# A change to a kernel

A Trainium2 kernel in raw Bass. Each change is traced through the code before it is run; then its result is given, and at the end why.

## The inputs

From the reference program:

~~~python
kernel_name = 'mk_seq_postln_d2_jaxref_r8_558f04'
~~~

The reference program's inputs, by name, type and shape:

~~~text
L0_attn_hidden_states: float32 [4, 512, 512]
L0_attn_Wq: float32 [512, 512]
L0_attn_Wk: float32 [128, 512]
L0_attn_Wv: float32 [128, 512]
L0_attn_Wo: float32 [512, 512]
L0_ffn_gate_qweight: int32 [64, 1376]
L0_ffn_gate_scales: float16 [4, 1376]
L0_ffn_gate_zeros: int32 [4, 172]
L0_ffn_up_qweight: int32 [64, 1376]
L0_ffn_up_scales: float16 [4, 1376]
L0_ffn_up_zeros: int32 [4, 172]
L0_ffn_down_qweight: int32 [172, 512]
L0_ffn_down_scales: float16 [11, 512]
L0_ffn_down_zeros: int32 [11, 64]
L1_attn_w_down: float32 [128, 512]
L1_attn_b_down: float32 [128]
L1_attn_w_up: float32 [512, 128]
L1_attn_b_up: float32 [512]
L1_attn_gate1: float32 []
L1_attn_hy_in_w: float32 [552, 128]
L1_attn_hy_conv_w: float32 [288, 1, 7]
L1_attn_hy_conv_b: float32 [288]
L1_attn_hy_dt_bias: float32 [4]
L1_attn_hy_A_log: float32 [4]
L1_attn_hy_D: float32 [4]
L1_attn_hy_fcD_w: float32 [4, 256]
L1_attn_hy_norm_w: float32 [256]
L1_attn_hy_out_w: float32 [128, 256]
L1_ffn_gate_w: int32 [512, 1792]
L1_ffn_gate_z: int32 [4, 1792]
L1_ffn_gate_s: float32 [4, 1792]
L1_ffn_up_w: int32 [512, 1792]
L1_ffn_up_z: int32 [4, 1792]
L1_ffn_up_s: float32 [4, 1792]
L1_ffn_down_w: int32 [1792, 512]
L1_ffn_down_z: int32 [14, 512]
L1_ffn_down_s: float32 [14, 512]
~~~

## The kernel

This version passes the check below. Parts that the changes do not touch are left out, as marked.

~~~python
from contextlib import ExitStack
import numpy as np
import concourse.bass as bass
from concourse import mybir
F32 = mybir.dt.float32
F16 = mybir.dt.float16
BF16 = mybir.dt.bfloat16
I32 = mybir.dt.int32
ACT = mybir.ActivationFunctionType
ALU = mybir.AluOpType
AX = mybir.AxisListType.X
P = 128
NB, S, D = 4, 512, 512
NI = S // P
NT = NB * NI
KD = D // P
NH, NKV, HD = 32, 8, 16
NREP = NH // NKV
QKV = (NH + 2 * NKV) * HD
QK = (NH + NKV) * HD
VW = 34
W_SCALE = 256.0
INTER0, INTER1 = 1376, 1792
PACK = 8
DM, DIN, DST, NHY = 128, 256, 16, 4
CONV = DIN + 2 * DST
PROJ = 2 * DIN + 2 * DST + 2 * NHY
MASKED = -1e30
EPS = 1e-5
def bcast(ap, axis, n):
    shape = list(ap.shape)
    shape.insert(axis, n)
    return ap.unsqueeze(axis).broadcast_to(shape)
class Own:
    def __init__(self, eng, sem):
        self.eng, self.sem, self.base, self.n = eng, sem, 0, 0
    def did(self, ins):
        ins.then_inc(self.sem, 1)
        self.n += 1
        return self.base + self.n
    def wait(self, mark):
        self.eng.wait_ge(self.sem, mark)
    def link(self, ins):
        self.wait(self.did(ins))
    def enter(self, i, per):
        self.start, self.per = self.base + self.n, per
        self.base, self.n = self.start + i * per, 0
    def leave(self, times):
        assert self.n == self.per, f"steps of the loop's body: {self.n}, not {self.per}"
        self.base, self.n = self.start + times * self.per, 0
class Ffn:
    def __init__(self, inter):
        self.inter = inter
        self.tiles = [(f * P, min(P, inter - f * P)) for f in range(-(-inter // P))]
        self.n = len(self.tiles)
def units_of_batch():
    out = []
    for i in range(NI):
        w = (i + 1) * P
        g = 512 // w
        out += [(i, w, h, g) for h in range(0, NH, g)]
    return out
NLD1 = 16
DVE_LOOP = 131
POOL_LOOP = 44
DVE_FFN1 = 16
UNITS = units_of_batch()
NU = len(UNITS)
OG = 8
NOG = NH // OG
LAST = {i: max(n for n, u in enumerate(UNITS) if u[0] == i) for i in range(NI)}
OG_END = {}
for _n, (_i, _w, _h, _g) in enumerate(UNITS):
    if (_h + _g) % OG == 0:
        OG_END[_n] = _i * NOG + (_h + _g) // OG - 1
F0 = Ffn(INTER0)
NGU = 2 * F0.n
H2 = S // 2
GU_AT = {1 + 8 * n // 3: n for n in range(NGU)}
DOWN0 = 2 + max(GU_AT) + 2
DP = 5
DOWN_AT = {DOWN0 + (DP + 1) * i + k: (i, k) for i in range(NI) for k in range(DP)}
Y_AT = {DOWN0 + (DP + 1) * i + DP: i for i in range(NI)}
FTR_AT = {DOWN0 + 8 + 5 * i: i for i in range(NI - 1)}
UEND = NU + 17
W1C = 448
CHG = [(k, c) for k in "gu" for c in range(0, INTER1, W1C)]
# ... lines 88 to 90 left out
def build(nc, A):
    ctx = ExitStack()
    sems = {}
    def sem(name):
        if name not in sems:
            sems[name] = ctx.enter_context(nc.semaphore(name))
        return sems[name]
    def allocator(stack):
        return lambda name, shape, dt=F32: stack.enter_context(nc.sbuf_tensor(name, shape, dt))
    f0, f1 = Ffn(INTER0), Ffn(INTER1)
    with ctx:
        sb = allocator(ctx)
        ps = ctx.enter_context(nc.psum_tensor("ps", [P, 8, 512], F32))
# ... lines 104 to 108 left out
        L = ExitStack()
        lb = allocator(L)
        w0 = {k: [lb(f"w0{k}{p}", [P, KD, INTER0] if k in "gu" else [P, f0.n, D], F16) for p in "hl"] for k in "gud"}
# ... lines 112 to 117 left out
        V = lb("V", [P, NI, NKV, VW], F16)
        Pe = lb("Pe", [P, 2, 512])
        pth = lb("pth", [P, 3, 512], F16)
        ptl = lb("ptl", [P, 3, 512], F16)
        nmax = lb("nmax", [P, 4, 4])
# ... lines 123 to 136 left out
        LI = ExitStack()
        li = allocator(LI)
        int0 = [li(f"int0{p}", [P, f0.n, S], F16) for p in "hl"]
# ... lines 140 to 146 left out
        HW = INTER0 // 2
        LS = ExitStack()
# ... lines 149 to 158 left out
        sg = lb("sg", [P, 2, H2])
        prod = lb("prod", [P, 2, H2])
        y16 = lb("y16", [P, 2, D], F16)
# ... lines 162 to 167 left out
        xh = lb("xh", [P, KD, S], F16)
        xl = lb("xl", [P, KD, S], F16)
        L.close()
        C = ExitStack()
        cb = allocator(C)
        w1 = {k: [cb(f"w1{k}{p}", [P, KD, INTER1] if k in "gu" else [P, f1.n, D], F16) for p in "hl"] for k in "gud"}
        CH = ExitStack()
# ... lines 175 to 186 left out
        CX = ExitStack()
# ... lines 188 to 194 left out
        CI = ExitStack()
# ... lines 196 to 215 left out
        CB = cb("CB", [P, NI, 16])
        Rf = cb("Rf", [P, NI, 3, 3, NHY])
        Sb = cb("Sb", [P, NI, 3, 3, NHY])
        M = cb("M", [P, NI, NB, NB, NHY])
# ... lines 220 to 233 left out
        zs_dram = {k: nc.dram_tensor(f"zs_{k}", [16, INTER0], F16, kind="Internal").ap() for k in "gud"}
        x2_dram = nc.dram_tensor("x2_dram", [NT, P, D], F32, kind="Internal").ap()
        w1_dram = {k: [nc.dram_tensor(f"w1_{k}{p}", [KD, P, INTER1] if k in "gu" else [f1.n, P, D], F16, kind="Internal").ap() for p in "hl"]
# ... lines 237 to 243 left out
        def w1_chunk(b, c):
            if c < len(CHG):
                k, c0 = CHG[c]
                return k, b, slice(c0, c0 + W1C), W1C
            return "d", ND1 * b + c - len(CHG), slice(0, D), D
        def one(ap, g, cols):
            return ap[bass.ds(g, 1), :, cols].rearrange("o p n -> (o p) n")
        NC1 = NC1R * NB + f1.n - ND1 * NB
        def ffn0_bank(b, n):
            return 7 if b is not None else 6 + n % 2
        def rows0(k, g):
            return min(P, INTER0 - g * P) if k == "d" else P
        t1 = yy[:, :, :].rearrange("p a b -> p (a b)")[:, 0:3 * CONV].rearrange("p (l c) -> p l c", l=3)
# ... lines 257 to 262 left out
        def xs_b(st, m):
            return bcast(xc[:, st, m, 0:DIN].rearrange("p (h c) -> p h c", h=NHY), 1, NB)
        def m_b(st, m):
            return bcast(M[:, st, :, m, :], 3, DIN // NHY)
        def w1_load(sp, c, k, g, cols, n):
            sp.wait_ge(sem("w1_lo"), c)
            sp.dma_start(vq[:, 0:n].bitcast(I32), one(w1_rows[k], g, cols)).then_inc(sem("ld_w1c"), 16)
            sp.dma_start(vz[:, 0:n], A[f"z1{k}"][bass.ds(g, 1), cols].rearrange("o n -> (o n)").partition_broadcast(P)).then_inc(sem("ld_w1c"), 16)
            sp.dma_start(vs[:, 0:n], A[f"s1{k}"][bass.ds(g, 1), cols].rearrange("o n -> (o n)").partition_broadcast(P)).then_inc(sem("ld_w1c"), 16)
        def w1_store(sp, c, k, g, cols, n):
            sp.wait_ge(sem("w1_lo"), c + 1)
            sp.dma_start(one(w1_dram[k][0], g, cols), vh[:, 0:n]).then_inc(sem("st_w1"), 16)
            sp.dma_start(one(w1_dram[k][1], g, cols), vl[:, 0:n]).then_inc(sem("st_w1"), 16)
        def sp_round(sp, b, more):
            for c in range(NC1R + 1):
                if c < NC1R:
                    w1_load(sp, NC1R * b + c, *w1_chunk(b, c))
                if c:
                    w1_store(sp, NC1R * b + c - 1, *w1_chunk(b, c - 1))
            if more:
                sp.wait_ge(sem("x1_sum"), NI * b + NI)
                sp.dma_start(xin[:, :, :], x_rows[bass.ds(b + 1, 1)].rearrange("o p i d -> (o p) i d")).then_inc(sem("ld_x"), 16)
        @block.sync
        def _(sp):
            sp.dma_start(shift[:, :], A["shift"]).then_inc(sem("ld_shift"), 16)
# ... lines 288 to 300 left out
            for c, (k, g, c0, n) in enumerate(CH0):
# ... lines 302 to 307 left out
                sp.dma_start(pk[0:r, c % 2, 0:n], src).then_inc(sem(f"ld_pk{c % 2}"), 16)
                sp.dma_start(zb[0:r, c % 2, 0:n], zs_dram[k][g, c0:c0 + n].partition_broadcast(r)).then_inc(sem(f"ld_pk{c % 2}"), 16)
                sp.dma_start(w0[k][1][0:r, g, c0:c0 + n], A[f"s0{k}"][g, c0:c0 + n].partition_broadcast(r)).then_inc(sem(f"ld_pk{c % 2}"), 16)
            sp.wait_ge(sem("w0_ready"), 1)
            sp_round(sp, 0, True)
# ... lines 313 to 363 left out
        def ffn_pool(pool, b, f, s, prod_, inter):
            for j, (_, n) in enumerate(f.tiles):
                pool.wait_ge(sem(s + "_hi"), f.n * b + j + 1)
                pool.tensor_tensor(inter[1][0:n, j, :], prod_[0:n, j % 2, :], inter[0][0:n, j, :], ALU.subtract).then_inc(sem(s + "_lo"), 1)
        def w1_prep(pool, own, c, n):
            pool.wait_ge(sem("ld_w1c"), 48 * (c + 1))
            q, z, hi, lo = (t[:, 0:n] for t in (vq, vz, vh, vl))
            own.link(pool.tensor_tensor(q.bitcast(I32), q.bitcast(I32), z, ALU.subtract))
            pool.sem_inc(sem("w1_i"), 1)
            own.link(pool.tensor_scalar(q, q.bitcast(I32), W_SCALE, 0.0, ALU.mult, ALU.add))
            own.link(pool.tensor_tensor(q, q, vs[:, 0:n], ALU.mult))
            pool.sem_inc(sem("w1_i"), 1)
            pool.wait_ge(sem("st_w1"), 32 * c)
            pool.sem_inc(sem("w1_i"), 1)
            own.link(pool.tensor_scalar(hi, q, 1.0, 0.0, ALU.mult, ALU.add))
            pool.tensor_tensor(lo, q, hi, ALU.subtract).then_inc(sem("w1_lo"), 1)
        def round_pool(pool, own, b, f):
            if b is not None and f is not None:
# ... lines 382 to 385 left out
            for u in range(UEND):
# ... lines 387 to 392 left out
                            pool.wait_ge(sem("ve1"), NI * b + i + 1)
                            pool.tensor_tensor(rstd[:, i % 2:i % 2 + 1], ve[:, i % 2:i % 2 + 1], neghalf[:, 0:1], ALU.pow).then_inc(sem("rstd1"), 1)
                if f is not None:
                    if u - 2 in GU_AT:
                        n = GU_AT[u - 2]
                        j, half = divmod(n, 2)
                        r, cols = f0.tiles[j][1], slice(half * H2, half * H2 + H2)
                        pool.wait_ge(sem("f0_hi"), NGU * f + n + 1)
                        pool.tensor_tensor(int0[1][0:r, j, cols], prod[0:r, n % 2, :], int0[0][0:r, j, cols], ALU.subtract).then_inc(sem("f0_lo"), 1)
                    if u - 1 in Y_AT:
                        i = Y_AT[u - 1]
# ... lines 404 to 407 left out
        def layer1_pool(pool):
# ... lines 409 to 411 left out
            for p in range(2):
# ... lines 413 to 417 left out
                for st in range(NI):
# ... lines 419 to 421 left out
                    v = rs[:, st, :]
                    pool.tensor_scalar(v, ss[:, st, :], 1.0 / DIN, EPS, ALU.mult, ALU.add).then_inc(sem("h_ve"), 1)
                    pool.wait_ge(sem("h_ve"), NI * p + st + 1)
                    pool.tensor_tensor(v, v, neghalf[:, :], ALU.pow).then_inc(sem("h_rs"), 1)
# ... lines 426 to 434 left out
        def _(pool):
            own = Own(pool, sem("own_pool"))
            own.did(pool.memset(identf[:, :], 0.0))
            own.did(pool.memset(identh[:, :], 0.0))
            own.did(pool.memset(identb[:, :], 0.0))
            own.link(pool.memset(mask[:, :], 0.0))
            for t in (identf, identh, identb):
                own.did(pool.affine_select(out=t[:, :], in_=t[:, :], compare_op=ALU.not_equal, fill=1.0, base=0,
                                           pattern=[[-1, P]], channel_multiplier=1))
            own.did(pool.affine_select(out=mask[:, :], in_=mask[:, :], compare_op=ALU.is_ge, fill=MASKED, base=0,
                                       pattern=[[-1, P]], channel_multiplier=1))
            own.did(pool.memset(neghalf[:, :], -0.5))
            own.did(pool.memset(V[:, :, :, 2 * HD + 1:VW], 0.0))
            own.did(pool.memset(stk[:, :, :, :, :, :], 0.0))
            own.link(pool.memset(V[:, :, :, 2 * HD:2 * HD + 1], 1.0))
            pool.sem_inc(sem("consts"), 1)
            for c, (k, g, c0, n) in enumerate(CH0):
                r = rows0(k, g)
                hi, lo = (w0[k][p][0:r, g, c0:c0 + n] for p in (0, 1))
                pool.wait_ge(sem("deq_d"), c + 1)
                own.link(pool.tensor_tensor(wv[0:r, 0:n], hi, lo, ALU.mult))
                own.link(pool.tensor_scalar(hi, wv[0:r, 0:n], 1.0, 0.0, ALU.mult, ALU.add))
                own.link(pool.tensor_tensor(lo, wv[0:r, 0:n], hi, ALU.subtract))
            pool.sem_inc(sem("w0_ready"), 1)
            round_pool(pool, own, 0, None)
            with pool.Fori(0, NB - 1) as f:
                own.enter(f, POOL_LOOP)
                round_pool(pool, own, f + 1, f)
                own.leave(NB - 1)
            for g in range(ND1 * NB, f1.n):
                w1_prep(pool, own, NC1R * NB + g - ND1 * NB, D)
            round_pool(pool, own, None, NB - 1)
            pool.sem_inc(sem("loop_pool"), 1)
            layer1_pool(pool)
        def stage_act(act, b, i):
# ... lines 470 to 479 left out
            for gi in (0, 2):
                act.wait_ge(sem("str"), 4 * NI * b + 4 * i + gi + 1)
                dst = (qT if gi < 2 else kT)[:, 0:8, i * P:(i + 1) * P]
                act.activation(dst, ps[:, 4, :].bitcast(F16).rearrange("p (a n) -> p a n", a=8), ACT.Copy).then_inc(sem("ste_act"), 1)
        def ffn_act(act, b, f, s, sg_, prod_, inter):
            for j in range(f.n + 1):
                if j < f.n:
                    n = f.tiles[j][1]
                    act.wait_ge(sem(s + "_gu"), f.n * b + j + 1)
                    if j >= 2:
                        act.wait_ge(sem(s + "_prod"), f.n * b + j - 1)
                    act.activation(sg_[0:n, j % 2, :], ps[0:n, j % 2, :], ACT.Silu, scale=1.0 / W_SCALE).then_inc(sem(s + "_sg"), 1)
                if j >= 1:
                    n = f.tiles[j - 1][1]
                    act.wait_ge(sem(s + "_prod"), f.n * b + j)
                    act.activation(inter[0][0:n, j - 1, :], prod_[0:n, (j - 1) % 2, :], ACT.Copy).then_inc(sem(s + "_hi"), 1)
        def projections_act(act, b):
            for i in range(NI):
                act.wait_ge(sem("xtr"), NI * b + i + 1)
                if i >= 2:
                    act.wait_ge(sem("proj"), NI * b + i - 1)
                act.activation(xT[:, i % 2, :, :].rearrange("p k n -> p (k n)"), ps[:, 6 + i % 2, :], ACT.Copy).then_inc(sem("xte"), 1)
                if i >= 1:
                    stage_act(act, b, i - 1)
            stage_act(act, b, NI - 1)
        def ffn0_input_act(act, b, i):
            act.wait_ge(sem("ftr"), NI * b + i + 1)
            act.activation(xh[:, :, i * P:(i + 1) * P], ps[:, 6, :].rearrange("p (k n) -> p k n", k=KD), ACT.Copy).then_inc(sem("fxh"), 1)
        def round_act(act, b, f):
            if b is not None:
                projections_act(act, b)
            for u in range(UEND):
                if b is not None:
                    if u < NU:
                        i, w, h0, g = UNITS[u]
                        act.wait_ge(sem("nmax"), NU * b + u + 1)
                        if u >= 2:
                            act.wait_ge(sem("ptr"), NU * b + u - 1)
                        for x in range(g):
                            ins = act.activation(Pe[:, u % 2, x * w:(x + 1) * w], ps[:, u % 2, x * w:(x + 1) * w], ACT.Exp,
                                                 bias=nmax[:, u % 4, x:x + 1])
                        ins.then_inc(sem("exp"), 1)
                    if 2 <= u <= NU + 1:
                        v = u - 2
                        i, w, h0, g = UNITS[v]
                        act.wait_ge(sem("ptr"), NU * b + v + 1)
                        if v >= 3:
                            act.wait_ge(sem("pv"), NU * b + v - 2)
                        act.activation(pth[:, v % 3, 0:g * w], ps[:, 2 + v % 2, 0:g * w], ACT.Copy).then_inc(sem("pth"), 1)
                    for i in range(NI):
                        if u == LAST[i] + 8:
                            act.wait_ge(sem("atr"), NI * b + i + 1)
                            act.activation(aT[:, :, :].rearrange("p k n -> p (k n)"), ps[:, 6, :], ACT.Copy).then_inc(sem("ate"), 1)
                    if u - 1 in FTR_AT:
                        ffn0_input_act(act, b, FTR_AT[u - 1])
                if f is not None:
                    if u - 1 in GU_AT:
                        n = GU_AT[u - 1]
                        r = f0.tiles[n // 2][1]
                        act.wait_ge(sem("f0_gu"), NGU * f + n + 1)
                        if n >= 2:
                            act.wait_ge(sem("f0_prod"), NGU * f + n - 1)
                        act.activation(sg[0:r, n % 2, :], ps[0:r, ffn0_bank(b, n), 0:H2], ACT.Tanh, scale=0.5 / W_SCALE).then_inc(sem("f0_sg"), 1)
                    if u - 2 in GU_AT:
                        n = GU_AT[u - 2]
                        j, half = divmod(n, 2)
                        r = f0.tiles[j][1]
                        act.wait_ge(sem("f0_prod"), NGU * f + n + 1)
                        act.activation(int0[0][0:r, j, half * H2:half * H2 + H2], prod[0:r, n % 2, :], ACT.Copy).then_inc(sem("f0_hi"), 1)
                    if u in Y_AT:
                        i = Y_AT[u]
                        act.wait_ge(sem("f0_down"), NI * f + i + 1)
                        if i >= 2:
                            act.wait_ge(sem("x2_sum"), NI * f + i - 1)
                        act.activation(y16[:, i % 2, :], ps[:, ffn0_bank(b, i), :], ACT.Copy, scale=1.0 / W_SCALE).then_inc(sem("y16"), 1)
            if b is not None:
                ffn0_input_act(act, b, NI - 1)
        def layer1_act(act):
            act.wait_ge(sem("loop_dve"), 1)
            act.wait_ge(sem("loop_pe"), 1)
            act.wait_ge(sem("loop_pool"), 1)
            act.wait_ge(sem("ld_w1"), 16 * NLD1)
            act.wait_ge(sem("alog"), 1)
            act.activation(A8[:, :], A8[:, :], ACT.Exp)
            act.activation(al[:, 1:2], al[:, 0:1], ACT.Exp, scale=-1.0).then_inc(sem("c_exp"), 1)
            for l in range(NB):
                for i in range(NI):
                    act.wait_ge(sem("c1_tr"), NI * l + i + 1)
                    if i == 0 and l:
                        act.wait_ge(sem("c1_dn"), l)
                    act.activation(xTb[:, :, i * P:(i + 1) * P], ps[:, i, :].rearrange("p (k n) -> p k n", k=KD), ACT.Copy).then_inc(sem("c1_te"), 1)
                act.wait_ge(sem("c1_dn"), l + 1)
                act.activation(xmid[:, l, :], ps[:, 4 + l % 2, :], ACT.Gelu, bias=bdn[:, 0:1]).then_inc(sem("xmid"), 1)
            for p in range(2):
                for st in range(NI):
                    act.wait_ge(sem("h_in"), NI * p + st + 1)
                    if st or p:
                        act.wait_ge(sem("h_taps"), NI * p + st)
                        act.wait_ge(sem("h_conv"), NI * p + st)
                    act.activation(zg[:, st, :, :], ps[:, 0:NB, 0:DIN], ACT.Silu)
                    act.activation(xraw[:, :, 0:DIN], ps[:, 0:NB, DIN:2 * DIN], ACT.Copy)
                    bc = ps[:, 4 + st % 2, 0:NB * 64].rearrange("p (l c) -> p l c", l=NB)
                    act.activation(dtr[:, NI * st:NI * st + NB, :], bc[:, :, 2 * DST:2 * DST + 2 * NHY], ACT.Copy)
                    act.activation(xraw[:, :, DIN:CONV], bc[:, :, 0:2 * DST], ACT.Copy).then_inc(sem("h_raw"), 1)
                    act.wait_ge(sem("h_conv"), NI * p + st + 1)
                    act.activation(xc[:, st, :, :], yc, ACT.Silu).then_inc(sem("h_x"), 1)
                act.wait_ge(sem("h_v"), p + 1)
                act.activation(sm["e"][:, :, :], sm["e"][:, :, :], ACT.Exp, scale=-1.0).then_inc(sem("h_e"), 1)
                act.wait_ge(sem("h_adt"), p + 1)
                act.activation(sm["da"][:, :, :], sm["da"][:, :, :], ACT.Exp).then_inc(sem("h_da"), 1)
                for st in range(NI):
                    act.wait_ge(sem("h_y"), NI * p + st + 1)
                    for l in range(NB):
                        ins = act.activation(ty[:, l, :], yy[:, l, :], ACT.Square, accum_out=ss[:, st, l:l + 1])
                    ins.then_inc(sem("h_ss"), 1)
                    act.wait_ge(sem("h_ytr"), NI * p + st + 1)
                    act.activation(yT[:, :, :], ps[:, 4:6, :], ACT.Copy).then_inc(sem("h_yT"), 1)
            for t in range(NT):
                act.wait_ge(sem("x3tr"), t + 1)
                act.activation(x3h[:, :, t * P:(t + 1) * P], ps[:, 4 + t % 2, :].rearrange("p (k n) -> p k n", k=KD), ACT.Copy).then_inc(sem("x3h"), 1)
            with act.Fori(0, NB) as b:
                ffn_act(act, b, f1, "f1", sg1, prod1, int1)
        @block.scalar
        def _(act):
            act.wait_ge(sem("consts"), 1)
            round_act(act, 0, None)
            with act.Fori(0, NB - 1) as f:
                round_act(act, f + 1, f)
            round_act(act, None, NB - 1)
            act.sem_inc(sem("loop_act"), 1)
            layer1_act(act)
        def layer_norm_1(dve, own, r, st, m, v, ready):
            own.link(dve.bn_stats(st[:, :], r))
            dve.sem_inc(sem("bn"), 1)
            own.link(dve.bn_aggr(m, st[:, :]))
            dve.tensor_scalar(v, m[:, 1:2], EPS, None, ALU.add).then_inc(ready, 1)
        def rope(dve, own, b, i):
            dve.wait_ge(sem("proj"), NI * b + i + 1)
            base = 2 * (i % 2)
            src = ps[:, base:base + 2, :].rearrange("p k n -> p (k n)")[:, 0:QK].rearrange("p (h c t) -> p h c t", h=NH + NKV, t=2)
            cs, sn = (t[:, i, :] for t in (costab, sintab))
            d_c = qk_c[:, :].rearrange("p (h c) -> p h c", h=NH + NKV)
            d_s = qk_s[:, :].rearrange("p (h c t) -> p h c t", h=NH + NKV, t=2)
            own.did(dve.tensor_tensor(d_c, src.rearrange("p h c t -> p h (c t)"), bcast(cs, 1, NH + NKV), ALU.mult))
            s2 = sn.rearrange("p (c t) -> p c t", t=2)
            own.did(dve.tensor_tensor(d_s[:, :, :, 0], src[:, :, :, 1], bcast(s2[:, :, 0], 1, NH + NKV), ALU.mult))
            own.link(dve.tensor_tensor(d_s[:, :, :, 1], src[:, :, :, 0], bcast(s2[:, :, 1], 1, NH + NKV), ALU.mult))
            dve.tensor_tensor(qk[:, i % 2, :], qk_c[:, :], qk_s[:, :], ALU.add).then_inc(sem("qk"), 1)
            dve.wait_ge(sem("st_hi"), NI * b + i + 1)
            q = qk[:, i % 2, 0:NH * HD].rearrange("p (h c) -> p h c", h=NH)
            k = qk[:, i % 2, NH * HD:QK].rearrange("p (h c) -> p h c", h=NKV)
            for c in (0, 2):
                own.did(dve.scalar_tensor_tensor(out=stq[:, :, c + 1, :], in0=q, scalar=HD ** -0.5, in1=stq[:, :, c, :], op0=ALU.mult, op1=ALU.subtract))
            for v in (0, 1):
                own.did(dve.tensor_tensor(stk[:, :, v, v, 2:4, :], bcast(k, 2, 2), stk[:, :, v, v, 0:2, :], ALU.subtract))
            vp = ps[:, base + 1, QK - 512:QKV - 512].rearrange("p (g c) -> p g c", g=NKV)
            own.link(dve.tensor_tensor(V[:, i, :, HD:2 * HD], vp, V[:, i, :, 0:HD], ALU.subtract))
            dve.sem_inc(sem("st_lo"), 1)
            for gi in (1, 3):
                dve.wait_ge(sem("str"), 4 * NI * b + 4 * i + gi + 1)
                dst = (qT if gi < 2 else kT)[:, 8:16, i * P:(i + 1) * P]
                dve.tensor_copy(dst, ps[:, 5, :].bitcast(F16).rearrange("p (a n) -> p a n", a=8)).then_inc(sem("ste_dve"), 1)
        def out_bank(dve, own, b, v):
            n = OG_END[v]
            i, q = n // NOG, n % NOG
            dve.wait_ge(sem("pv"), NU * b + v + 1)
            if q == 0 and i >= 2:
                dve.wait_ge(sem("atr"), NI * b + i - 1)
            O = ps[:, 4 + n % 2, :].rearrange("p (h c) -> p h c", h=OG)
            own.did(dve.tensor_reduce(osum[:, :, :], O[:, :, 0:2 * HD].rearrange("p h (t c) -> p h c t", t=2), AX, ALU.add))
            own.link(dve.reciprocal(rinv[:, :], O[:, :, 2 * HD]))
            dve.sem_inc(sem("o_read"), 1)
            own.link(dve.tensor_tensor(attn[:, i % 2, q * OG * HD:(q + 1) * OG * HD].rearrange("p (h c) -> p h c", h=OG), osum[:, :, :],
                                       bcast(rinv[:, :], 2, HD), ALU.mult))
            if q == NOG - 1:
                dve.sem_inc(sem("attn"), 1)
        def ffn_dve(dve, b, f, s, sg_, prod_):
            for j, (_, n) in enumerate(f.tiles):
                dve.wait_ge(sem(s + "_sg"), f.n * b + j + 1)
                if j >= 2:
                    dve.wait_ge(sem(s + "_hi"), f.n * b + j - 1)
                    dve.wait_ge(sem(s + "_lo"), f.n * b + j - 1)
                dve.scalar_tensor_tensor(out=prod_[0:n, j % 2, :], in0=ps[0:n, 2 + j % 2, :], scalar=1.0 / W_SCALE, in1=sg_[0:n, j % 2, :],
                                         op0=ALU.mult, op1=ALU.mult).then_inc(sem(s + "_prod"), 1)
        def ffn0_input_dve(dve, b, i):
            dve.wait_ge(sem("fxh"), NI * b + i + 1)
            dve.tensor_tensor(xl[:, :, i * P:(i + 1) * P], ps[:, 6, :].rearrange("p (k n) -> p k n", k=KD), xh[:, :, i * P:(i + 1) * P],
                              ALU.subtract).then_inc(sem("fxl"), 1)
        def round_dve(dve, own, b, f):
            if f is not None:
# ... lines 670 to 672 left out
                for i in range(NI):
                    rope(dve, own, b, i)
            for u in range(UEND):
                if b is not None:
                    if u < NU:
                        i, w, h0, g = UNITS[u]
                        dve.wait_ge(sem("score"), NU * b + u + 1)
                        if u >= 4:
                            dve.wait_ge(sem("exp"), NU * b + u - 3)
                        dve.tensor_reduce(nmax[:, u % 4, 0:g], ps[:, u % 2, 0:g * w].rearrange("p (g w) -> p g w", g=g), AX, ALU.max,
                                          negate=True).then_inc(sem("nmax"), 1)
                    if 3 <= u <= NU + 2:
                        v = u - 3
                        i, w, h0, g = UNITS[v]
                        dve.wait_ge(sem("pth"), NU * b + v + 1)
                        if v >= 3:
                            dve.wait_ge(sem("pv"), NU * b + v - 2)
                        dve.tensor_tensor(ptl[:, v % 3, 0:g * w], ps[:, 2 + v % 2, 0:g * w], pth[:, v % 3, 0:g * w], ALU.subtract).then_inc(sem("ptl"), 1)
                    if u - 5 in OG_END:
                        out_bank(dve, own, b, u - 5)
                    for i in range(NI):
# ... lines 694 to 698 left out
                            dve.sem_inc(sem("x1_sum"), 1)
# ... lines 700 to 704 left out
                    if u - 2 in FTR_AT:
                        ffn0_input_dve(dve, b, FTR_AT[u - 2])
                if f is not None:
                    if u - 1 in GU_AT:
                        n = GU_AT[u - 1]
                        r = f0.tiles[n // 2][1]
                        bank = ps[0:r, ffn0_bank(b, n), :]
                        dve.wait_ge(sem("f0_sg"), NGU * f + n + 1)
                        if n >= 2:
                            dve.wait_ge(sem("f0_hi"), NGU * f + n - 1)
                            dve.wait_ge(sem("f0_lo"), NGU * f + n - 1)
                        own.link(dve.scalar_tensor_tensor(out=sg[0:r, n % 2, :], in0=sg[0:r, n % 2, :], scalar=1.0, in1=bank[:, 0:H2],
                                                          op0=ALU.add, op1=ALU.mult))
                        dve.scalar_tensor_tensor(out=prod[0:r, n % 2, :], in0=bank[:, H2:S], scalar=0.5 / W_SCALE ** 2, in1=sg[0:r, n % 2, :],
                                                 op0=ALU.mult, op1=ALU.mult).then_inc(sem("f0_prod"), 1)
                    if u - 1 in Y_AT:
                        i = Y_AT[u - 1]
                        dve.wait_ge(sem("y16"), NI * f + i + 1)
                        own.link(dve.tensor_tensor(x1r[:, i, :], y16[:, i % 2, :], x1r[:, i, :], ALU.add))
                        dve.sem_inc(sem("x2_sum"), 1)
# ... lines 725 to 878 left out
        def _(dve):
            own = Own(dve, sem("own_dve"))
            for n, k in enumerate("gud"):
                G, N8 = (KD, INTER0 // PACK) if k in "gu" else (f0.n, D // PACK)
                dve.wait_ge(sem("ld_zk"), 16 * (n + 1))
                z8 = zi[0:G, 0:N8 * PACK].rearrange("g (n j) -> g n j", j=PACK)
                for j in range(PACK):
                    m = own.did(dve.tensor_scalar(z8[:, :, j], zk[0:G, 0:N8], 4 * j, 15, ALU.logical_shift_right, ALU.bitwise_and))
                own.wait(m)
                dve.sem_inc(sem("zk_done"), 1)
                if n:
                    dve.wait_ge(sem("st_zs"), 16 * n)
                dve.tensor_scalar(zs[0:G, 0:N8 * PACK], zi[0:G, 0:N8 * PACK], W_SCALE, W_SCALE, ALU.mult, ALU.add).then_inc(sem("zs_done"), 1)
                dve.wait_ge(sem("zs_done"), n + 1)
            dve.wait_ge(sem("ld_shift"), 16)
            for c, (k, g, c0, n) in enumerate(CH0):
                r = rows0(k, g)
                dve.wait_ge(sem(f"ld_pk{c % 2}"), 48 * (c // 2 + 1))
                own.link(dve.tensor_scalar(nib[0:r, c % 2, 0:n], pk[0:r, c % 2, 0:n], shift[0:r, 0:1], 15, ALU.logical_shift_right, ALU.bitwise_and))
                dve.scalar_tensor_tensor(out=w0[k][0][0:r, g, c0:c0 + n], in0=nib[0:r, c % 2, 0:n], scalar=W_SCALE,
                                         in1=zb[0:r, c % 2, 0:n], op0=ALU.mult, op1=ALU.subtract).then_inc(sem("deq_d"), 1)
            dve.wait_ge(sem("ld_wa"), 64)
            dve.wait_ge(sem("consts"), 1)
            round_dve(dve, own, 0, None)
            with dve.Fori(0, NB - 1) as f:
                own.enter(f, DVE_LOOP)
                round_dve(dve, own, f + 1, f)
                own.leave(NB - 1)
            round_dve(dve, own, None, NB - 1)
            dve.sem_inc(sem("loop_dve"), 1)
            layer1_dve(dve, own)
# ... lines 910 to 942 left out
                    pe.wait_ge(sem("y16" if s == "f0" else "ob_sum"), NI * b + i - 1)
# ... lines 944 to 950 left out
        def projections_pe(pe, b, f):
            pe.wait_ge(sem("ld_x"), 16 * (b + 1))
            def xtr(i):
                for k in range(KD):
                    ins = pe.transpose(ps[:, 6 + i % 2, k * P:(k + 1) * P], xin[:, i, k * P:(k + 1) * P], identf[:, :])
                ins.then_inc(sem("xtr"), 1)
            if f is not None:
                pe.wait_ge(sem("fxl"), NI * b)
                pe.wait_ge(sem("y16"), NI * f)
            xtr(0)
            xtr(1)
# ... lines 962 to 977 left out
        def ffn0_input_pe(pe, b, i):
            pe.wait_ge(sem("x1"), NI * b + i + 1)
            pe.wait_ge(sem("x1_sum"), NI * b + max(i, NI - 2) + 1)
            if i:
                pe.wait_ge(sem("fxl"), NI * b + i)
            for k in range(KD):
                ins = pe.transpose(ps[:, 6, k * P:(k + 1) * P], x1[:, i, k * P:(k + 1) * P], identf[:, :])
            ins.then_inc(sem("ftr"), 1)
        def ffn0_gate_up_pe(pe, b, f, n):
            j, half = divmod(n, 2)
            c0, r = f0.tiles[j]
            bank = ps[0:r, ffn0_bank(b, n), :]
            ahead = 1 if b is not None else 2
            if n >= ahead:
                pe.wait_ge(sem("f0_prod"), NGU * f + n - ahead + 1)
            for at_m, m in enumerate("gu"):
                at = 0
                for k in range(KD):
                    for pw, px in ((0, xh), (0, xl), (1, xh)):
                        ins = pe.matmul(bank[:, at_m * H2:at_m * H2 + H2], w0[m][pw][:, k, c0:c0 + r], px[:, k, half * H2:half * H2 + H2],
                                        start=(at == 0), stop=(at == 3 * KD - 1))
                        at += 1
            ins.then_inc(sem("f0_gu"), 1)
        def ffn0_down_pe(pe, b, f, i, piece):
            ahead = 1 if b is not None else 2
            if piece == 0:
                if i == 0:
                    pe.wait_ge(sem("f0_lo"), NGU * (f + 1))
                    pe.wait_ge(sem("f0_prod"), NGU * (f + 1))
                if i >= ahead:
                    pe.wait_ge(sem("y16"), NI * f + i - ahead + 1)
            steps = [(j, r, pi, pw) for j, (_, r) in enumerate(f0.tiles) for pi, pw in ((0, 0), (0, 1), (1, 0))]
            each = -(-len(steps) // DP)
            for at in range(piece * each, min(len(steps), piece * each + each)):
                j, r, pi, pw = steps[at]
                ins = pe.matmul(ps[:, ffn0_bank(b, i), :], int0[pi][0:r, j, i * P:(i + 1) * P], w0["d"][pw][0:r, j, :],
                                start=(at == 0), stop=(at == len(steps) - 1))
            if piece == DP - 1:
                ins.then_inc(sem("f0_down"), 1)
        def round_pe(pe, b, f):
# ... lines 1018 to 1023 left out
            for u in range(UEND):
                if b is not None:
                    if u < NU:
                        i, w, h0, g = UNITS[u]
                        if u >= 2:
                            pe.wait_ge(sem("exp"), NU * b + u - 1)
                        for x in range(g):
                            h = h0 + x
                            pe.matmul(ps[:, u % 2, x * w:(x + 1) * w], qT[:, h // 2, i * P:(i + 1) * P], kT[:, 2 * (h // NREP) + h % 2, 0:w],
                                      start=True, stop=False)
                            ins = pe.matmul(ps[:, u % 2, (x + 1) * w - P:(x + 1) * w], identb[:, :], mask[:, :], start=False, stop=True)
                        ins.then_inc(sem("score"), 1)
                    if 2 <= u <= NU + 1:
                        v = u - 2
                        i, w, h0, g = UNITS[v]
                        pe.wait_ge(sem("exp"), NU * b + v + 1)
                        if v >= 2:
                            pe.wait_ge(sem("ptl"), NU * b + v - 1)
                        for c in range(0, g * w, P):
                            ins = pe.transpose(ps[:, 2 + v % 2, c:c + P], Pe[:, v % 2, c:c + P], identf[:, :])
                        ins.then_inc(sem("ptr"), 1)
                    if 4 <= u <= NU + 3:
                        v = u - 4
                        i, w, h0, g = UNITS[v]
                        pe.wait_ge(sem("ptl"), NU * b + v + 1)
                        n = i * NOG + h0 // OG
                        if h0 % OG == 0 and n >= 2:
                            pe.wait_ge(sem("o_read"), NI * NOG * b + n - 1)
                        for x in range(g):
                            h = h0 + x
                            dst = ps[:, 4 + n % 2, (h % OG) * 64:(h % OG) * 64 + VW]
                            for part, src in ((0, pth), (1, ptl)):
                                for j in range(i + 1):
                                    c = x * w + j * P
                                    ins = pe.matmul(dst, src[:, v % 3, c:c + P], V[:, j, h // NREP, :],
                                                    start=(part == 0 and j == 0), stop=(part == 1 and j == i))
                        ins.then_inc(sem("pv"), 1)
                    for i in range(NI):
                        if u == LAST[i] + 7:
                            pe.wait_ge(sem("attn"), NI * b + i + 1)
                            if i == NI - 1:
                                pe.wait_ge(sem("fxl"), NI * b + i)
                            elif i:
                                pe.wait_ge(sem("x1_sum"), NI * b + i)
                            for k in range(KD):
                                ins = pe.transpose(ps[:, 6, k * P:(k + 1) * P], attn[:, i % 2, k * P:(k + 1) * P], identf[:, :])
# ... lines 1070 to 1075 left out
                    if u in FTR_AT:
                        ffn0_input_pe(pe, b, FTR_AT[u])
                if f is not None:
                    if u in GU_AT:
                        ffn0_gate_up_pe(pe, b, f, GU_AT[u])
                    if u in DOWN_AT:
                        ffn0_down_pe(pe, b, f, *DOWN_AT[u])
            if b is not None:
# ... lines 1084 to 1148 left out
        def _(pe):
            pe.wait_ge(sem("consts"), 1)
            pe.wait_ge(sem("ld_wa"), 64)
            round_pe(pe, 0, None)
            pe.wait_ge(sem("w0_ready"), 1)
            with pe.Fori(0, NB - 1) as f:
                round_pe(pe, f + 1, f)
            round_pe(pe, None, NB - 1)
            pe.sem_inc(sem("loop_pe"), 1)
            layer1_pe(pe)
def rope_tables():
    inv = (1.0 / 10000.0 ** (np.arange(0, HD, 2, dtype=np.float32) / HD)).astype(np.float32)
    f = np.arange(S, dtype=np.float32)[:, None] * inv[None, :]
    c, s = np.cos(f), np.sin(f)
    return np.repeat(c, 2, axis=1), np.stack([-s, s], axis=-1).reshape(S, HD)
def kernel(**inputs):
# ... lines 1165 to 1189 left out
    A = {k[3:]: nc.dram_tensor(k, v.shape, mybir.dt.from_np(v.dtype), kind="ExternalInput").ap() for k, v in data.items()}
    A["out"] = nc.dram_tensor("out", (NB, S, D), F32, kind="ExternalOutput").ap()
# ... lines 1192 to 1194 left out
~~~

## The check

Each version is built for the chip and then run in the instruction-level simulator with its race detector on. The run must end, and the outputs must be finite and agree with the reference within bounds. A version can fail by a data race, a semaphore race, a deadlock, NaN or inf, wrong values, a read of memory that it has not written, or a refusal by the build. The simulator fills memory that was never written with NaN and refuses most reads of bytes that still belong to an earlier tile. The race detector takes semaphore waits and drains, with what follows from them, as order. Queue order serves between TensorE's matmuls and transposes, except in the row-tile case below; on another engine it does not order a compute instruction's write after an earlier compute instruction's read, whatever the distance. It also counts as data races, when nothing orders them, two engines on one PSUM bank and 32-partition quadrant, reads included; two matmuls from different row tiles of one tiling mode into one bank and quadrant; and two Pool instructions in which different Q7 cores both read or both write the same 16 partitions, the cores being counted from each operand's start partition. A wait on an engine's compute instruction covers its earlier compute instructions. Most reads of SBUF or PSUM bytes last written under another tensor's name are refused, padding included.

## Change 1, to the kernel above

~~~diff
--- before.py
+++ after.py
@@ -61,7 +61,7 @@
         out += [(i, w, h, g) for h in range(0, NH, g)]
     return out
 NLD1 = 16
-DVE_LOOP = 131
+DVE_LOOP = 109
 POOL_LOOP = 44
 DVE_FFN1 = 16
 UNITS = units_of_batch()
@@ -76,8 +76,16 @@
 F0 = Ffn(INTER0)
 NGU = 2 * F0.n
 H2 = S // 2
-GU_AT = {1 + 8 * n // 3: n for n in range(NGU)}
-DOWN0 = 2 + max(GU_AT) + 2
+G_AT = {1 + 2 * n * 4 // 3: n for n in range(NGU)}
+U_AT = {1 + (2 * n + 1) * 4 // 3: n for n in range(NGU)}
+OUT6 = [(LAST[i] + 7, LAST[i] + 11) for i in range(NI)]
+G_SLOT = {n: u for u, n in G_AT.items()}
+GU_BANK = {}
+for _u, _n in sorted(G_AT.items()):
+    _busy = any(lo - 2 <= _u <= hi for lo, hi in OUT6)
+    GU_BANK[_n] = 7 if _busy or GU_BANK.get(_n - 1) == 6 else 6
+GU_PREV = {n: max([m for m in range(n) if GU_BANK[m] == GU_BANK[n]], default=None) for n in range(NGU)}
+DOWN0 = max(U_AT) + 3
 DP = 5
 DOWN_AT = {DOWN0 + (DP + 1) * i + k: (i, k) for i in range(NI) for k in range(DP)}
 Y_AT = {DOWN0 + (DP + 1) * i + DP: i for i in range(NI)}
@@ -249,8 +257,10 @@
         def one(ap, g, cols):
             return ap[bass.ds(g, 1), :, cols].rearrange("o p n -> (o p) n")
         NC1 = NC1R * NB + f1.n - ND1 * NB
-        def ffn0_bank(b, n):
-            return 7 if b is not None else 6 + n % 2
+        def gu_bank(b, n):
+            return GU_BANK[n] if b is not None else 6 + n % 2
+        def down_bank(b, i):
+            return 7 if b is not None else 6 + i % 2
         def rows0(k, g):
             return min(P, INTER0 - g * P) if k == "d" else P
         t1 = yy[:, :, :].rearrange("p a b -> p (a b)")[:, 0:3 * CONV].rearrange("p (l c) -> p l c", l=3)
@@ -266,11 +276,13 @@
             return bcast(M[:, st, :, m, :], 3, DIN // NHY)
         def w1_load(sp, c, k, g, cols, n):
             sp.wait_ge(sem("w1_lo"), c)
+            sp.sem_inc(sem("sp_seen"), 1)
             sp.dma_start(vq[:, 0:n].bitcast(I32), one(w1_rows[k], g, cols)).then_inc(sem("ld_w1c"), 16)
             sp.dma_start(vz[:, 0:n], A[f"z1{k}"][bass.ds(g, 1), cols].rearrange("o n -> (o n)").partition_broadcast(P)).then_inc(sem("ld_w1c"), 16)
             sp.dma_start(vs[:, 0:n], A[f"s1{k}"][bass.ds(g, 1), cols].rearrange("o n -> (o n)").partition_broadcast(P)).then_inc(sem("ld_w1c"), 16)
         def w1_store(sp, c, k, g, cols, n):
             sp.wait_ge(sem("w1_lo"), c + 1)
+            sp.sem_inc(sem("sp_seen"), 1)
             sp.dma_start(one(w1_dram[k][0], g, cols), vh[:, 0:n]).then_inc(sem("st_w1"), 16)
             sp.dma_start(one(w1_dram[k][1], g, cols), vl[:, 0:n]).then_inc(sem("st_w1"), 16)
         def sp_round(sp, b, more):
@@ -281,6 +293,7 @@
                     w1_store(sp, NC1R * b + c - 1, *w1_chunk(b, c - 1))
             if more:
                 sp.wait_ge(sem("x1_sum"), NI * b + NI)
+                sp.sem_inc(sem("sp_seen"), 1)
                 sp.dma_start(xin[:, :, :], x_rows[bass.ds(b + 1, 1)].rearrange("o p i d -> (o p) i d")).then_inc(sem("ld_x"), 16)
         @block.sync
         def _(sp):
@@ -393,8 +406,8 @@
                             pool.wait_ge(sem("ve1"), NI * b + i + 1)
                             pool.tensor_tensor(rstd[:, i % 2:i % 2 + 1], ve[:, i % 2:i % 2 + 1], neghalf[:, 0:1], ALU.pow).then_inc(sem("rstd1"), 1)
                 if f is not None:
-                    if u - 2 in GU_AT:
-                        n = GU_AT[u - 2]
+                    if u - 3 in U_AT:
+                        n = U_AT[u - 3]
                         j, half = divmod(n, 2)
                         r, cols = f0.tiles[j][1], slice(half * H2, half * H2 + H2)
                         pool.wait_ge(sem("f0_hi"), NGU * f + n + 1)
@@ -509,7 +522,21 @@
             if b is not None:
                 projections_act(act, b)
             for u in range(UEND):
+                if f is not None and u - 1 in U_AT:
+                    n = U_AT[u - 1]
+                    r = f0.tiles[n // 2][1]
+                    act.wait_ge(sem("f0_gu"), NGU * f + n + 1)
+                    if n >= 2:
+                        act.wait_ge(sem("f0_prod"), NGU * f + n - 1)
+                    act.activation(sg[0:r, n % 2, :], ps[0:r, gu_bank(b, n), 0:H2], ACT.Tanh, scale=0.5 / W_SCALE).then_inc(sem("f0_sg"), 1)
                 if b is not None:
+                    if 2 <= u <= NU + 1:
+                        v = u - 2
+                        i, w, h0, g = UNITS[v]
+                        act.wait_ge(sem("ptr"), NU * b + v + 1)
+                        if v >= 3:
+                            act.wait_ge(sem("pv"), NU * b + v - 2)
+                        act.activation(pth[:, v % 3, 0:g * w], ps[:, 2 + v % 2, 0:g * w], ACT.Copy).then_inc(sem("pth"), 1)
                     if u < NU:
                         i, w, h0, g = UNITS[u]
                         act.wait_ge(sem("nmax"), NU * b + u + 1)
@@ -519,13 +546,6 @@
                             ins = act.activation(Pe[:, u % 2, x * w:(x + 1) * w], ps[:, u % 2, x * w:(x + 1) * w], ACT.Exp,
                                                  bias=nmax[:, u % 4, x:x + 1])
                         ins.then_inc(sem("exp"), 1)
-                    if 2 <= u <= NU + 1:
-                        v = u - 2
-                        i, w, h0, g = UNITS[v]
-                        act.wait_ge(sem("ptr"), NU * b + v + 1)
-                        if v >= 3:
-                            act.wait_ge(sem("pv"), NU * b + v - 2)
-                        act.activation(pth[:, v % 3, 0:g * w], ps[:, 2 + v % 2, 0:g * w], ACT.Copy).then_inc(sem("pth"), 1)
                     for i in range(NI):
                         if u == LAST[i] + 8:
                             act.wait_ge(sem("atr"), NI * b + i + 1)
@@ -533,15 +553,8 @@
                     if u - 1 in FTR_AT:
                         ffn0_input_act(act, b, FTR_AT[u - 1])
                 if f is not None:
-                    if u - 1 in GU_AT:
-                        n = GU_AT[u - 1]
-                        r = f0.tiles[n // 2][1]
-                        act.wait_ge(sem("f0_gu"), NGU * f + n + 1)
-                        if n >= 2:
-                            act.wait_ge(sem("f0_prod"), NGU * f + n - 1)
-                        act.activation(sg[0:r, n % 2, :], ps[0:r, ffn0_bank(b, n), 0:H2], ACT.Tanh, scale=0.5 / W_SCALE).then_inc(sem("f0_sg"), 1)
-                    if u - 2 in GU_AT:
-                        n = GU_AT[u - 2]
+                    if u - 3 in U_AT:
+                        n = U_AT[u - 3]
                         j, half = divmod(n, 2)
                         r = f0.tiles[j][1]
                         act.wait_ge(sem("f0_prod"), NGU * f + n + 1)
@@ -551,7 +564,7 @@
                         act.wait_ge(sem("f0_down"), NI * f + i + 1)
                         if i >= 2:
                             act.wait_ge(sem("x2_sum"), NI * f + i - 1)
-                        act.activation(y16[:, i % 2, :], ps[:, ffn0_bank(b, i), :], ACT.Copy, scale=1.0 / W_SCALE).then_inc(sem("y16"), 1)
+                        act.activation(y16[:, i % 2, :], ps[:, down_bank(b, i), :], ACT.Copy, scale=1.0 / W_SCALE).then_inc(sem("y16"), 1)
             if b is not None:
                 ffn0_input_act(act, b, NI - 1)
         def layer1_act(act):
@@ -673,21 +686,36 @@
                 for i in range(NI):
                     rope(dve, own, b, i)
             for u in range(UEND):
+                if b is not None and 3 <= u <= NU + 2:
+                    v = u - 3
+                    i, w, h0, g = UNITS[v]
+                    dve.wait_ge(sem("pth"), NU * b + v + 1)
+                    if v >= 3:
+                        dve.wait_ge(sem("pv"), NU * b + v - 2)
+                    dve.tensor_tensor(ptl[:, v % 3, 0:g * w], ps[:, 2 + v % 2, 0:g * w], pth[:, v % 3, 0:g * w], ALU.subtract).then_inc(sem("ptl"), 1)
+                if f is not None and u - 2 in U_AT:
+                    n = U_AT[u - 2]
+                    r = f0.tiles[n // 2][1]
+                    dve.wait_ge(sem("f0_m"), NGU * f + n + 1)
+                    if n >= 2:
+                        dve.wait_ge(sem("f0_hi"), NGU * f + n - 1)
+                        dve.wait_ge(sem("f0_lo"), NGU * f + n - 1)
+                    dve.scalar_tensor_tensor(out=prod[0:r, n % 2, :], in0=ps[0:r, gu_bank(b, n), H2:S], scalar=0.5 / W_SCALE ** 2,
+                                             in1=sg[0:r, n % 2, :], op0=ALU.mult, op1=ALU.mult).then_inc(sem("f0_prod"), 1)
+                if b is not None and u < NU:
+                    i, w, h0, g = UNITS[u]
+                    dve.wait_ge(sem("score"), NU * b + u + 1)
+                    if u >= 4:
+                        dve.wait_ge(sem("exp"), NU * b + u - 3)
+                    dve.tensor_reduce(nmax[:, u % 4, 0:g], ps[:, u % 2, 0:g * w].rearrange("p (g w) -> p g w", g=g), AX, ALU.max,
+                                      negate=True).then_inc(sem("nmax"), 1)
+                if f is not None and u - 1 in U_AT:
+                    n = U_AT[u - 1]
+                    r = f0.tiles[n // 2][1]
+                    dve.wait_ge(sem("f0_sg"), NGU * f + n + 1)
+                    dve.scalar_tensor_tensor(out=sg[0:r, n % 2, :], in0=sg[0:r, n % 2, :], scalar=1.0, in1=ps[0:r, gu_bank(b, n), 0:H2],
+                                             op0=ALU.add, op1=ALU.mult).then_inc(sem("f0_m"), 1)
                 if b is not None:
-                    if u < NU:
-                        i, w, h0, g = UNITS[u]
-                        dve.wait_ge(sem("score"), NU * b + u + 1)
-                        if u >= 4:
-                            dve.wait_ge(sem("exp"), NU * b + u - 3)
-                        dve.tensor_reduce(nmax[:, u % 4, 0:g], ps[:, u % 2, 0:g * w].rearrange("p (g w) -> p g w", g=g), AX, ALU.max,
-                                          negate=True).then_inc(sem("nmax"), 1)
-                    if 3 <= u <= NU + 2:
-                        v = u - 3
-                        i, w, h0, g = UNITS[v]
-                        dve.wait_ge(sem("pth"), NU * b + v + 1)
-                        if v >= 3:
-                            dve.wait_ge(sem("pv"), NU * b + v - 2)
-                        dve.tensor_tensor(ptl[:, v % 3, 0:g * w], ps[:, 2 + v % 2, 0:g * w], pth[:, v % 3, 0:g * w], ALU.subtract).then_inc(sem("ptl"), 1)
                     if u - 5 in OG_END:
                         out_bank(dve, own, b, u - 5)
                     for i in range(NI):
@@ -705,18 +733,6 @@
                     if u - 2 in FTR_AT:
                         ffn0_input_dve(dve, b, FTR_AT[u - 2])
                 if f is not None:
-                    if u - 1 in GU_AT:
-                        n = GU_AT[u - 1]
-                        r = f0.tiles[n // 2][1]
-                        bank = ps[0:r, ffn0_bank(b, n), :]
-                        dve.wait_ge(sem("f0_sg"), NGU * f + n + 1)
-                        if n >= 2:
-                            dve.wait_ge(sem("f0_hi"), NGU * f + n - 1)
-                            dve.wait_ge(sem("f0_lo"), NGU * f + n - 1)
-                        own.link(dve.scalar_tensor_tensor(out=sg[0:r, n % 2, :], in0=sg[0:r, n % 2, :], scalar=1.0, in1=bank[:, 0:H2],
-                                                          op0=ALU.add, op1=ALU.mult))
-                        dve.scalar_tensor_tensor(out=prod[0:r, n % 2, :], in0=bank[:, H2:S], scalar=0.5 / W_SCALE ** 2, in1=sg[0:r, n % 2, :],
-                                                 op0=ALU.mult, op1=ALU.mult).then_inc(sem("f0_prod"), 1)
                     if u - 1 in Y_AT:
                         i = Y_AT[u - 1]
                         dve.wait_ge(sem("y16"), NI * f + i + 1)
@@ -983,21 +999,26 @@
             for k in range(KD):
                 ins = pe.transpose(ps[:, 6, k * P:(k + 1) * P], x1[:, i, k * P:(k + 1) * P], identf[:, :])
             ins.then_inc(sem("ftr"), 1)
-        def ffn0_gate_up_pe(pe, b, f, n):
+        def ffn0_gate_up_pe(pe, b, f, n, m):
             j, half = divmod(n, 2)
             c0, r = f0.tiles[j]
-            bank = ps[0:r, ffn0_bank(b, n), :]
-            ahead = 1 if b is not None else 2
-            if n >= ahead:
-                pe.wait_ge(sem("f0_prod"), NGU * f + n - ahead + 1)
-            for at_m, m in enumerate("gu"):
-                at = 0
-                for k in range(KD):
-                    for pw, px in ((0, xh), (0, xl), (1, xh)):
-                        ins = pe.matmul(bank[:, at_m * H2:at_m * H2 + H2], w0[m][pw][:, k, c0:c0 + r], px[:, k, half * H2:half * H2 + H2],
-                                        start=(at == 0), stop=(at == 3 * KD - 1))
-                        at += 1
-            ins.then_inc(sem("f0_gu"), 1)
+            cols = slice(0, H2) if m == "g" else slice(H2, S)
+            if m == "g":
+                before = GU_PREV[n] if b is not None else (n - 2 if n >= 2 else None)
+                if before is not None:
+                    pe.wait_ge(sem("f0_prod"), NGU * f + before + 1)
+                if b is not None and GU_BANK[n] == 6:
+                    done = sum(hi < G_SLOT[n] for lo, hi in OUT6)
+                    if done:
+                        pe.wait_ge(sem("x1_sum"), NI * b + done)
+            at = 0
+            for k in range(KD):
+                for pw, px in ((0, xh), (0, xl), (1, xh)):
+                    ins = pe.matmul(ps[0:r, gu_bank(b, n), cols], w0[m][pw][:, k, c0:c0 + r], px[:, k, half * H2:half * H2 + H2],
+                                    start=(at == 0), stop=(at == 3 * KD - 1))
+                    at += 1
+            if m == "u":
+                ins.then_inc(sem("f0_gu"), 1)
         def ffn0_down_pe(pe, b, f, i, piece):
             ahead = 1 if b is not None else 2
             if piece == 0:
@@ -1010,7 +1031,7 @@
             each = -(-len(steps) // DP)
             for at in range(piece * each, min(len(steps), piece * each + each)):
                 j, r, pi, pw = steps[at]
-                ins = pe.matmul(ps[:, ffn0_bank(b, i), :], int0[pi][0:r, j, i * P:(i + 1) * P], w0["d"][pw][0:r, j, :],
+                ins = pe.matmul(ps[:, down_bank(b, i), :], int0[pi][0:r, j, i * P:(i + 1) * P], w0["d"][pw][0:r, j, :],
                                 start=(at == 0), stop=(at == len(steps) - 1))
             if piece == DP - 1:
                 ins.then_inc(sem("f0_down"), 1)
@@ -1061,6 +1082,8 @@
                     for i in range(NI):
                         if u == LAST[i] + 7:
                             pe.wait_ge(sem("attn"), NI * b + i + 1)
+                            if f is not None:
+                                pe.wait_ge(sem("f0_prod"), NGU * f + 1 + max(n for n in range(NGU) if GU_BANK[n] == 6 and G_SLOT[n] < u))
                             if i == NI - 1:
                                 pe.wait_ge(sem("fxl"), NI * b + i)
                             elif i:
@@ -1076,8 +1099,10 @@
                     if u in FTR_AT:
                         ffn0_input_pe(pe, b, FTR_AT[u])
                 if f is not None:
-                    if u in GU_AT:
-                        ffn0_gate_up_pe(pe, b, f, GU_AT[u])
+                    if u in G_AT:
+                        ffn0_gate_up_pe(pe, b, f, G_AT[u], "g")
+                    if u in U_AT:
+                        ffn0_gate_up_pe(pe, b, f, U_AT[u], "u")
                     if u in DOWN_AT:
                         ffn0_down_pe(pe, b, f, *DOWN_AT[u])
             if b is not None:
~~~

### Trace

1. The hunks in order.
   - `DVE_LOOP` goes 131 to 109.
   - `GU_AT` splits into `G_AT`/`U_AT`, with tables `OUT6`, `G_SLOT`, `GU_BANK`, `GU_PREV`; `DOWN0` is redefined.
   - `ffn0_bank` becomes `gu_bank` (PSUM 6 or 7) and `down_bank`.
   - SP gains `sem_inc(sem("sp_seen"), 1)` in three places.
   - Pool's low half of `int0` moves to `u - 3 in U_AT`.
   - ACT: tanh moves to the top of a step, `pth` goes before exp, the high copy moves to `u - 3`, and `y16` reads `down_bank`.
   - DVE: `ptl` comes first, then `prod`, `nmax`, and the in-place `sg` product under the new semaphore `f0_m`.
   - PE: gate and up become separate calls with new `f0_prod` and `x1_sum` waits, and the attn transposes gain an `f0_prod` wait.

2. Tables. F0.n = 11, NGU = 22, NU = 88, LAST = 7, 23, 55, 87, UEND = 105.
   - G slots, n = 0..21: 1,3,6,9,11,14,17,19,22,25,27,30,33,35,38,41,43,46,49,51,54,57.
   - U slots: 2,5,7,10,13,15,18,21,23,26,29,31,34,37,39,42,45,47,50,53,55,58.
   - Keys are unique, and every U(n) lies strictly between G(n) and G(n+1), so PE works G0,U0,G1,U1 and so on.
   - DOWN0 = 58+3 = 61, as before (2+57+2).
   - OUT6 = (14,18),(30,34),(62,66),(94,98).
   - Bank 6 holds n = 0,2,4,7,9,13,15,17,19,21; the rest are in bank 7.

3. `DVE_LOOP`. The removed block held one `own.link` for each of 22 n, and its replacement increments `f0_m`. 131-22 = 109, so `leave`'s assertion stays consistent. The DVE first product is ordered to the second by `dve.wait_ge(sem("f0_m"), NGU * f + n + 1)`, met only by DVE's own increments. This closes.

4. PSUM flags. Gate starts on columns 0:256 of a bank, and up starts later on 256:512 of the same bank. By the Trainium skill's PSUM page a first matmul clears the bank's written bits, not its data. The gate group has stopped by then, so its sums stay. Does another group enter that bank between G(n) and U(n)? Bank 6: n=4 spans 11..13 and the transposes come at 14; n=9 spans 25..26, before 30; n=21 spans 57..58, before 62. None intrudes.

5. Reuse of a bank by the next G. ACT's tanh reads the bank, `f0_sg` releases the DVE product, and `f0_m` leads to `prod`, whose `f0_prod` ends all reads. PE waits `f0_prod` at `before + 1` with `GU_PREV`. n=6 waits on n=5, n=7 on n=4, n=11 on n=10. For n=0 and n=1 there is no previous entry; the earlier content is the projection's `xtr` in banks 6 and 7. `projections_pe` waits `fxl` and `y16` for the older contents; the later waits for `xte` are left out, but ACT's copy to `xT` feeds the projections whose scores follow. With b None the banks alternate and n-2 is awaited. No race appears.

6. Bank 6 against the attention output. At u=14 PE waits `f0_prod` for n=4, at 30 for n=9, at 62 and 94 for n=21: each is the latest gate/up user of bank 6. In the other direction, n=7 at 19 and n=9 at 25 require `x1_sum` 4b+1, and n=13 onward 4b+2. These cover the last DVE reading of bank 6, as far as the name and the OUT6 span show; the increment is printed, its step's condition is left out. `ffn0_input_pe` begins at 69, after n=21 was awaited at 62.

7. Could a new wait deadlock? Worst case one: PE at u=30, n=11 waits for n=10's `prod`, which DVE does in step 29+2 = 31.
   - DVE 31 first does `ptl` 28, needing `pth` 28 from ACT 30, needing `ptr` 28, which PE issued earlier in step 30.
   - `prod` 10 needs `f0_m` of DVE 30, needing ACT 30's tanh, needing U at PE 29.
   - DVE 30's `nmax` needs score 30, issued at the start of PE 30. Score 31 is not needed, because `prod` stands ahead of `nmax`.

   It proceeds; with the old order of `nmax` first it would not have.

8. Worst case two: PE at u=14 waits on `prod` 4, in DVE 15. It needs `pth` 12 at ACT 14 (from `ptr` 12, PE 14, already issued), `pv` count 10 (PE 13), and `f0_m` at DVE 14 from tanh at ACT 14 and U at PE 13. All precede the wait. Case three: n=6 at 17 needs `prod` 5 at DVE 17, whose inputs are ptr 14 and U at 15; this proceeds too.
   PE 19 needs `x1_sum` for i=0; OUT6's end of 18 suggests DVE 18, whose score 18 is issued. The exact step is in left-out lines of `round_dve`.

9. ACT reorder. `pth` u-2 needs `ptr` u-2, in PE step u, which needs exp of unit u-2 (ACT step u-2) and `ptl` of unit u-4 (DVE step u-1, first item, from `pth` u-4 at ACT u-2). So exp u is not required first. Exp u needs `nmax` u, needing score u, needing exp u-2. No cycle. Tanh at the top of step u needs U at PE u-1, which needs only ACT steps up to u-1.

10. Buffers of two. Tanh n overwrites `sg[n%2]` after `f0_prod` n-1, that is, n-2 finished. `prod[n%2]` is rewritten after `f0_hi` and `f0_lo` n-1. Two successive n lie at least five slots apart, so `hi`/`lo` at U+3 come before the rewriting at U+7 or later. The last `hi`/`lo` falls at step 61, equal to DOWN0: PE waits there for `f0_lo` 22(f+1) and `f0_prod`, having already issued score 61 and ptr 59, which ACT 61, DVE 60 and Pool 61 need. No block is visible. `int0` rewritten next round follows ACT's `f0_down` waits, Pool following through `f0_hi`.

11. xh and xl. U of n=21 reads them at 58; ACT rewrites at 70 after `ftr`, raised by a later transpose. The Trainium skill says matmuls complete in program order, so the reads are done.

12. `sp_seen` has one incrementing engine and no printed wait; the DMA still follows the `w1_lo` or `x1_sum` wait on SP's stream. Operands: each DVE `scalar_tensor_tensor` takes one PSUM input and one SBUF input, both from partition 0, which is legal. `f0_m` has a single incrementer.

13. Weighing. No fault was found. The riskiest access is PE's gate matmul of n=7 into bank 6 at step 19, after the attention output of i=0; `pe.wait_ge(sem("x1_sum"), NI * b + done)` closes it, and the reverse direction is closed by the `f0_prod` wait before the transposes. The remaining doubt is a cycle or bank use in left-out lines. The forecast is that the version passes.

Verdict before the run: it passes the check (chance of passing: 85 in 100).

### Result

The version passed the check.

## Why change 1 passed

A near version failed with a data race:

~~~text
PsumBankConflict: PSUM bank conflict (core 0): Activation READ(ps) and the earlier PE WRITE(ps) both use PSUM bank 7, partitions 0-31, and nothing orders them: the earlier instruction is PE instruction #1666 and engine Activation is only synchronized with PE instructions through #1644.
Prior Instruction I-9972 :  PE Matmult out=[dt.float32@ps_set+3840:[[4096, 128], [1, 256]]] in=[dt.float16@xh_set+1536:[[2048, 128], [1, 256]], dt.float16@w0uh_set+4128:[[5504, 128], [1, 128]]] start_tensor_calc=False stop_tensor_calc=False tile_size=(128, 128) tile_position=(0, 0) 
[cut]
~~~

From that version to this one (the hunks that bear on the fault; 12 others are left out):

~~~diff
--- before.py
+++ after.py
@@ -511,11 +523,11 @@
                 projections_act(act, b)
             for u in range(UEND):
-                if f is not None and u - 1 in G_AT:
-                    n = G_AT[u - 1]
+                if f is not None and u - 1 in U_AT:
+                    n = U_AT[u - 1]
                     r = f0.tiles[n // 2][1]
-                    act.wait_ge(sem("f0_g"), NGU * f + n + 1)
+                    act.wait_ge(sem("f0_gu"), NGU * f + n + 1)
                     if n >= 2:
                         act.wait_ge(sem("f0_prod"), NGU * f + n - 1)
-                    act.activation(sg[0:r, n % 2, :], ps[0:r, ffn0_bank(b, n), 0:H2], ACT.Tanh, scale=0.5 / W_SCALE).then_inc(sem("f0_sg"), 1)
+                    act.activation(sg[0:r, n % 2, :], ps[0:r, gu_bank(b, n), 0:H2], ACT.Tanh, scale=0.5 / W_SCALE).then_inc(sem("f0_sg"), 1)
                 if b is not None:
                     if 2 <= u <= NU + 1:
@@ -989,17 +1000,24 @@
                 ins = pe.transpose(ps[:, 6, k * P:(k + 1) * P], x1[:, i, k * P:(k + 1) * P], identf[:, :])
             ins.then_inc(sem("ftr"), 1)
-        def ffn0_gate_up_pe(pe, b, f, n, m, cols, read, done):
+        def ffn0_gate_up_pe(pe, b, f, n, m):
             j, half = divmod(n, 2)
             c0, r = f0.tiles[j]
-            ahead = 1 if b is not None else 2
-            if n >= ahead:
-                pe.wait_ge(sem(read), NGU * f + n - ahead + 1)
+            cols = slice(0, H2) if m == "g" else slice(H2, S)
+            if m == "g":
+                before = GU_PREV[n] if b is not None else (n - 2 if n >= 2 else None)
+                if before is not None:
+                    pe.wait_ge(sem("f0_prod"), NGU * f + before + 1)
+                if b is not None and GU_BANK[n] == 6:
+                    done = sum(hi < G_SLOT[n] for lo, hi in OUT6)
+                    if done:
+                        pe.wait_ge(sem("x1_sum"), NI * b + done)
             at = 0
             for k in range(KD):
                 for pw, px in ((0, xh), (0, xl), (1, xh)):
-                    ins = pe.matmul(ps[0:r, ffn0_bank(b, n), cols], w0[m][pw][:, k, c0:c0 + r], px[:, k, half * H2:half * H2 + H2],
+                    ins = pe.matmul(ps[0:r, gu_bank(b, n), cols], w0[m][pw][:, k, c0:c0 + r], px[:, k, half * H2:half * H2 + H2],
                                     start=(at == 0), stop=(at == 3 * KD - 1))
                     at += 1
-            ins.then_inc(sem(done), 1)
+            if m == "u":
+                ins.then_inc(sem("f0_gu"), 1)
         def ffn0_down_pe(pe, b, f, i, piece):
             ahead = 1 if b is not None else 2
@@ -1081,7 +1101,7 @@
                 if f is not None:
                     if u in G_AT:
-                        ffn0_gate_up_pe(pe, b, f, G_AT[u], "g", slice(0, H2), "f0_m", "f0_g")
+                        ffn0_gate_up_pe(pe, b, f, G_AT[u], "g")
                     if u in U_AT:
-                        ffn0_gate_up_pe(pe, b, f, U_AT[u], "u", slice(H2, S), "f0_prod", "f0_u")
+                        ffn0_gate_up_pe(pe, b, f, U_AT[u], "u")
                     if u in DOWN_AT:
                         ffn0_down_pe(pe, b, f, *DOWN_AT[u])
~~~

The easiest place to break is ACT's tanh reading the gate half of a bank while PE is still writing the up half of that same bank. In this version the tanh starts only after `act.wait_ge(sem("f0_gu"), NGU * f + n + 1)`, and PE raises `f0_gu` only under `if m == "u":`, on the last up matmul.

The near version waited on `f0_g`, raised after the gate alone, so the up matmuls ran unordered beside the tanh. Its message fits. The PE write at +3840 is 7*512+256, the up half of bank 7. The weights are `w0uh` at 4128 = 3*1376 and `xh` at 1536 = 3*512, so k=3 of the up product for n=0. The ACT instruction is not named; likely it is that n's tanh. The message forbids the pair, and the Trainium skill on PSUM says the same: two engines in one bank and quadrant collide even at disjoint columns.

The next gate in a bank waits `f0_prod` of `GU_PREV[n]`, after the last read. The near version's gate waited only `f0_m`, so it likely also met DVE's `prod` read; not run.

On a chip. No chip run of this version is shown, and a pass in the simulator leaves that open.

The trace in hindsight. The forecast was right. Step 5 decided reuse of a bank: `f0_prod` at `before + 1` follows the last read. The trace never posed the collision the near version met, tanh beside the up matmuls; steps 7 to 9 only noted in passing that the tanh needs U.

Step 10 is false in "Two successive n lie at least five slots apart": successive U slots are 2 or 3 apart (2, 5, 7). It is n and n+2 that are at least 5 apart, which still gives its U+7. It also names DVE 60 among the steps that need score 61 or ptr 59: DVE 60 needs neither, and it is DVE 61, whose `nmax` 61 feeds ACT 61's exp, that needs score 61. PE has issued that score by then, so the conclusion stands.

Steps 5, 6 and 8 rested partly on left-out lines, for the `xte` waits and the step that raises `x1_sum`. The pass settles, for the simulator only, the doubts about a cycle and about bank 6.

To carry over. To carry over, when two products share one PSUM bank and quadrant and a split moves the completion signal, check that the first reader waits for the last matmul into that bank and quadrant, or that the later matmuls wait for that reader; a wait only for the half it reads is not enough.
